# A change to a kernel

A Trainium2 kernel in raw Bass. Each change is traced through the code before it is run; then its result is given, and at the end why.

## The inputs

The reference program's inputs, by name, type and shape:

~~~text
x: float32 [12500, 128]
src: int32 [200000]
dst: int32 [200000]
edge_attr_64: float32 [200000, 64]
L0_gnn_W1: float32 [256, 128]
L0_gnn_b1: float32 [128]
L0_gnn_W2: float32 [128, 1]
L0_gnn_b2: float32 [1]
L0_gnn_Wl: float32 [128, 128]
L0_gnn_bl: float32 [128]
L1_gnn_W1: float32 [320, 128]
L1_gnn_b1: float32 [128]
L1_gnn_ln_g: float32 [128]
L1_gnn_ln_b: float32 [128]
L1_gnn_W2: float32 [128, 128]
L1_gnn_b2: float32 [128]
L1_gnn_gate_w: float32 [64, 1]
L1_gnn_gate_b: float32 [1]
L1_gnn_W_ih: float32 [384, 128]
L1_gnn_b_ih: float32 [384]
L1_gnn_W_hh: float32 [384, 128]
L1_gnn_b_hh: float32 [384]
~~~

## The kernel

This version passes the check below. Parts that the changes do not touch are left out, as marked.

~~~python
from contextlib import ExitStack, contextmanager
import concourse.bass as bass
from concourse import mybir
from concourse.alu_op_type import AluOpType as ALU
ACT = mybir.ActivationFunctionType
F32 = mybir.dt.float32
BF16 = mybir.dt.bfloat16
I32 = mybir.dt.int32
I16 = mybir.dt.int16
P = 128
N = 12500
E = 200000
D = 128
DE = 64
# ... lines 15 to 18 left out
STEPS = BLOCKS * P
G = 8
R = 4
GROUPS = STEPS // G
# ... lines 23 to 33 left out
        ap, engines=(engine,), min_val=0, max_val=most,
# ... lines 35 to 39 left out
    def sem(name):
        held.append(nc.alloc_semaphore(name))
        return held[-1]
# ... lines 43 to 85 left out
def weights_work(nc, s, ins, ctx, turn):
    sb = lambda name, shape, dt: ctx.enter_context(nc.sbuf_tensor(name, shape, dt))
    sem = s.sem
    raw = sb("w1_raw", [P, 4, D], F32)
    total = sb("w1_total", [P, 4], F32)
    mean = sb("w1_mean", [P, 4], F32)
    w2 = sb("w2_raw", [P, D], F32)
    wih, whh = sb("wih_raw", [P, 3, D], F32), sb("whh_raw", [P, 3, D], F32)
# ... lines 94 to 106 left out
    def load(sp):
# ... lines 108 to 114 left out
        sp.dma_start(whh[:, :, :], ins["L1_gnn_W_hh"].rearrange("(j p) d -> p j d", p=P)).then_inc(w_in, 16)
# ... lines 116 to 120 left out
    def store(sp):
# ... lines 122 to 125 left out
        sp.dma_start(s.wfold[:, :], fold[:, :]).then_inc(rows_out, 16)
        sp.dma_start(s.whh[:, :], whhT[:, :]).then_inc(rows_out, 16)
# ... lines 128 to 146 left out
    def centre(dve):
        dve.wait_ge(w_in, 16 * 11)
        dve.reduce_sum(total[:, :], raw[:, :, :], axis=mybir.AxisListType.X).then_inc(chain, 1)
        dve.wait_ge(chain, 1)
        dve.tensor_scalar(mean[:, :], total[:, :], 1.0 / D, None, ALU.mult).then_inc(chain, 1)
# ... lines 152 to 180 left out
def sort_plan():
# ... lines 182 to 197 left out
    plan, total, at = [], 2, 0
    for e in passes:
# ... lines 200 to 202 left out
        total, at = total + adds, left
    return plan
def sorted_at():
    _, before, adds, _, left = sort_plan()[-1]
# ... lines 207 to 214 left out
    for n, (e, before, adds, at, left) in enumerate(sort_plan()):
# ... lines 216 to 248 left out
    for e, before, adds, at, left in sort_plan():
# ... lines 250 to 262 left out
    for e, before, adds, at, left in sort_plan():
# ... lines 264 to 270 left out
def prepare_stage(nc, s, ins):
    with ExitStack() as ctx:
        sb = lambda name, shape, dt: ctx.enter_context(nc.sbuf_tensor(name, shape, dt))
        sem = s.sem
# ... lines 275 to 282 left out
        xT = sb("xT", [P, 2, 2 * P], F32)
# ... lines 284 to 301 left out
        with nc.Block() as block:
            @block.sync
            def _(sp):
# ... lines 305 to 325 left out
                sp.dma_start(s.bx[0:N, D:2 * D], ins["x"][:, :]).then_inc(x_copied, 16)
# ... lines 327 to 363 left out
            def _(act):
                def products(first, end):
                    for i in range(first, end):
                        if i < NG:
# ... lines 368 to 370 left out
                            nc.scalar.copy(xT[:, i % 2, :], xtp[:, i % 2, 0:2]).then_inc(xT_evac, 1)
# ... lines 372 to 440 left out
def regroup_stage(nc, s, ins):
    with ExitStack() as ctx:
        sb = lambda name, shape, dt: ctx.enter_context(nc.sbuf_tensor(name, shape, dt))
        sem = s.sem
# ... lines 445 to 450 left out
        counted, flag_made, edges_in = sem("falls_counted_up"), sem("flag_made"), sem("edges_again")
        numbered, keyed, key_out = sem("numbered"), sem("keyed"), sem("key_out")
# ... lines 453 to 459 left out
        with nc.Block() as block:
            @block.sync
            def _(sp):
                with sp.If(unsorted(sp, mybir.EngineType.SP)):
# ... lines 464 to 473 left out
                    with sp.Fori(0, CHUNKS - 1) as c:
                        sp.dma_start(edge[:, :], s.order[bass.ds(c * P, P), :]).then_inc(edge_in, 16)
                        sp.wait_ge(fetched, c * 32 + 32)
                        sp.sem_inc(go_sp, 1)
                        sp.dma_start(flat[bass.ds(c * P, P), :], key[:, :]).then_inc(moved, 16)
                        sp.dma_start(s.grouped_features[bass.ds(c * P, P), :], features[:, :]).then_inc(moved, 16)
# ... lines 480 to 487 left out
            def _(pool):
                with pool.If(unsorted(pool, mybir.EngineType.Pool)):
                    nc.gpsimd.iota(number[:, :], [[1, EC]], base=BASE, channel_multiplier=EC).then_inc(numbered, 1)
                    pool.wait_ge(key_out, 16)
                    with pool.Fori(0, CHUNKS) as c:
                        pool.wait_ge(edge_in, c * 16 + 16)
                        pool.sem_inc(go_pool, 1)
                        for rows, table in ((key, s.edge_key), (features, ins["edge_attr_64"])):
                            pool.indirect_dma_start(
                                out=rows[:, :], out_offset=None, in_=table[:, :],
                                in_offset=bass.IndirectOffsetOnAxis(ap=edge[:, 0:1], axis=0),
# ... lines 499 to 534 left out
def schedule_stage(nc, s):
    LAYERS = (0, 1)
    OFFSET = 2048
    with ExitStack() as ctx:
        def sb(name, shape, dt):
            return [ctx.enter_context(nc.sbuf_tensor(f"{name}_{l}", shape, dt)) for l in LAYERS]
        def sem(name):
            return [s.sem(f"{name}_{l}") for l in LAYERS]
# ... lines 543 to 549 left out
        before, smaller = sb("before", [TILES, TILES], F32), sb("smaller", [TILES, TILES], F32)
# ... lines 551 to 556 left out
        columns = sb("columns_sb", [P, GROUPS + 2, 2, G], I32)
# ... lines 558 to 568 left out
        counted = ctx.enter_context(nc.psum_tensor("counted", [P, 4, 512], F32))
# ... lines 570 to 580 left out
        chunk_made, tiles_made, made, stored = sem("chunk_made"), sem("tiles_made"), sem("made"), sem("stored")
# ... lines 582 to 589 left out
        rows_in = [[s.sem(f"rows_in{l}_{n}") for n in range(len(quads))] for l in LAYERS]
        with nc.Block() as block:
            @block.sync
            def _(sp):
# ... lines 594 to 608 left out
                def columns_out(l):
                    sp.wait_ge(made[l], 2 * len(quads) + 1)
                    sp.dma_start(s.columns[l][:, :, :, :], columns[l][:, :, :, :]).then_inc(stored[l], 16)
# ... lines 612 to 625 left out
            def _(pool):
                for l, keys in enumerate((s.keys0, s.keys1)):
                    pool.wait_ge(chunk_made[l], 1)
                    for b in range(BLOCKS):
                        pool.indirect_dma_start(
# ... lines 631 to 636 stand in the diff
                    pe.wait_ge(ended_made[l], 1)
                    for side_of in range(2):
                        for j in range(BLOCKS):
                            last = nc.tensor.matmul(few[l][0:TILES, side_of:side_of + 1],
                                                    ended[l][:, j, 1 - side_of:1 - side_of + TILES],
# ... lines 642 to 662 left out
                def count_steps(l):
                    if l:
                        pe.wait_ge(made[0], 2 * len(quads) + 1)
# ... lines 666 to 669 left out
                def turn_keys(l, quad):
                    b, e = quads[quad]
                    n = l * len(quads) + quad
                    pe.wait_ge(rows_in[l][quad], 16 * (e - b))
# ... lines 674 to 696 left out
            def _(dve):
# ... lines 698 to 701 left out
                for l in LAYERS:
                    dve.memset(ended[l][:, :, 0:1], 0.0)
                    dve.memset(columns[l][:, 0:2, 1, :], 0)
                    dve.memset(columns[l][:, GROUPS:GROUPS + 2, :, :], 0).then_inc(made[l], 1)
# ... lines 706 to 776 left out
                def place_tiles(l):
# ... lines 778 to 803 left out
                    dve.reduce_max(most[l][:, :, :], mids[l][:, :, :], axis=mybir.AxisListType.X).then_inc(sides[l], 1)
# ... lines 805 to 807 left out
                def split_keys(l, quad):
# ... lines 809 to 821 left out
                    dve.tensor_scalar(columns[l][:, groups, 0, :],
                                      stepkey[l].bitcast(I32)[:, cut].rearrange("p (g k) -> p g k", k=G), LOW, None,
                                      ALU.bitwise_and).then_inc(made[l], 1)
# ... lines 825 to 830 left out
                    dve.wait_ge(made[l], 1)
                    behind = slice(groups.start + 1 + l, groups.stop + 1 + l)
                    dve.scalar_tensor_tensor(
                        columns[l].bitcast(F32)[:, behind, 1, :],
                        counted[:, quad, 0:(e - b) * P].rearrange("p (g k) -> p g k", k=G), -float(P),
                        side[l][:, cut].rearrange("p (g k) -> p g k", k=G), ALU.mult, ALU.add).then_inc(made[l], 1)
# ... lines 837 to 856 left out
START0, START1 = 19, 18
# ... lines 858 to 861 left out
def loop_slots(engine, steps, nodes, last):
# ... lines 863 to 880 left out
    for g in range(GROUPS, last + 1):
        steps(g, g % R, g // R)
        nodes(g, g % R, g // R)
def most_tiles(g, most):
    if isinstance(g, int):
        return 0 if g < THREE else 3 if g < TWO else 2
    return most
def pair_at(start, q, o, phase):
# ... lines 889 to 891 left out
    if isinstance(i, int) and not 0 <= i < PAIRS:
        return None
    return i
def later(i, n):
    return not isinstance(i, int) or i >= n
def has(g, back):
    return not isinstance(g, int) or 0 <= g - back < GROUPS
def used(g, n):
    return not isinstance(g, int) or g >= n
def layer0_stage(nc, s, ins):
    W = D + 1
    LAST = START0 + 4 * (PAIRS - 1) + 15
    with ExitStack() as ctx:
        sb = lambda name, shape, dt: ctx.enter_context(nc.sbuf_tensor(name, shape, dt))
        ps = lambda name, shape, dt: ctx.enter_context(nc.psum_tensor(name, shape, dt))
# ... lines 907 to 913 stand in the diff
        off, off_made = sb("off", [P, G * P], F32), sem("off_made")
        logit = sb("logit", [P, 2, G], F32)
        sig = sb("sig", [P, 2, G], F32)
        mask = sb("mask", [P, 2, G], F32)
# ... lines 918 to 920 left out
        pre = ps("pre", [P, G, D], F32)
        out = ps("scattered", [P, 3, 512], F32)
        fixed = ps("fixed", [P, 2, D], F32)
        lane, weight = fixed[:, 0, :], fixed[:, 1, :]
        fixed_made = sem("fixed_made")
        slot = [(k // 3, (k % 3) * W) for k in range(G)]
# ... lines 927 to 933 stand in the diff
        issue, act_go, sp_go, dve_go = sem("issue"), sem("act_go"), sem("sp_go"), sem("dve_go")
        tile_order = sb("order_row", [1, TILES], I16)
        step_rows = sb("step_rows0", [2, STEPS], I16)
        tile_of, in_bank = step_rows[0:1, :], step_rows[1:2, :]
        few_tiles = sb("few_tiles0", [1, 3 * GROUPS], I16)
        acc = s.acc
        wl, bias = sb("wl", [P, D], F32), sb("bias_rows", [P, 2, D], F32)
# ... lines 941 to 959 left out
        def tile_pair(engine, i):
            if isinstance(i, int) and i == PAIRS - 1:
                return load_values(nc, engine, tile_order[0:1, 2 * i:2 * i + 1], TILES - 2) + (TILES - 1,)
            return load_values(nc, engine, tile_order[0:1, bass.ds(i * 2, 2)], TILES - 2)
        with nc.Block() as block:
            @block.sync
            def _(sp):
                def load_cols(g, q):
                    sp.dma_start(cols[q][:, :, :].rearrange("p a k -> p (a k)"),
                                 s.columns[0].rearrange("p g a k -> p (g a k)")[:, bass.ds(g * (2 * G), 2 * G)]
                                 ).then_inc(cols_in[q], 16)
                def load_spread(g, q):
                    row = s.place_rows[0].rearrange("s e -> (s e)").rearrange("(a n) -> a n", a=1)
                    sp.dma_start(spread[q][:, :], row[:, bass.ds(g * (G * P), G * P)].to_broadcast([P, G * P])
                                 ).then_inc(spread_in[q], 16)
                def rows_of(table, tile, last_one):
                    if last_one:
                        return table[(TILES - 1) * P:N, :]
                    return table[bass.ds(tile * P, P), :]
                def load_x(i, there, done, padded):
                    tiles = tile_pair(mybir.EngineType.SP, i)
                    for t in range(2):
                        last_one = isinstance(i, int) and i == PAIRS - 1 and t == 1
# ... lines 983 to 985 left out
                        sp.dma_start(there[rows, t, :], rows_of(ins["x"], tiles[t], last_one)).then_inc(done, 16)
                def store_tiles(i, table, made, done):
                    tiles = tile_pair(mybir.EngineType.SP, i)
                    for t in range(2):
                        tile = tiles[t] * P
                        there = table[tile:tile + P, :] if isinstance(tile, int) else table[bass.ds(tile, P), :]
                        sp.dma_start(there, made[:, t, :]).then_inc(done, 16)
# ... lines 993 to 1006 left out
                sp.dma_start(bias[:, :, :].rearrange("p a d -> p (a d)"),
                             s.plain_rows[:, 0:2 * D].to_broadcast([P, 2 * D])).then_inc(w_in, 16)
                next1 = s.layer1
                for there, table in ((next1.tile_of, s.tile_of[1]), (next1.edge_of, s.edge_of),
                                     (next1.tile_order[:, :], s.tile_order[1]), (next1.in_bank, s.place_in_bank[1]),
                                     (next1.few_tiles[:, :], s.few_tiles[1])):
                    sp.dma_start(there, table[:, :]).then_inc(next1.steps_in, 16)
# ... lines 1014 to 1018 left out
                for side in range(2):
                    there = slice(side * DE, (side + 1) * DE)
                    sp.dma_start(next1.w1e2[there, side, 0:D], s.w1e[:, :]).then_inc(next1.w_in, 16)
                    sp.dma_start(next1.w1e2[there, side, D:W], ins["L1_gnn_gate_w"]).then_inc(next1.w_in, 16)
                sp.dma_start(next1.wfold[:, :], s.wfold[:, :]).then_inc(next1.w_in, 16)
                sp.dma_start(next1.whh[:, :], s.whh[:, :]).then_inc(next1.w_in, 16)
                sp.dma_start(next1.bias[:, :], s.row_parts[:, 4 * D:8 * D]).then_inc(next1.w_in, 16)
# ... lines 1026 to 1031 stand in the diff
                        sp.sem_inc(sp_go, 1)
                        if used(g, R + 1):
                            sp.wait_ge(hotw_made, (o - 1) * (2 * R) + 2 * q)
                            sp.sem_inc(sp_go, 1)
                        load_cols(g, q)
# ... lines 1037 to 1040 left out
                def nodes(g, q, o):
                    i = pair_at(START0, q, o, 2)
                    if i is not None:
                        if later(i, 1):
# ... lines 1045 to 1048 left out
                    if i is not None:
                        if later(i, 1):
# ... lines 1051 to 1073 left out
            def _(pool):
                for q in range(R):
                    nc.gpsimd.memset(bx[q][:, :, 2 * D:2 * D + 1], 1.0).then_inc(zeroed, 1)
                def gather(q):
                    for k in range(G):
                        pool.indirect_dma_start(
# ... lines 1080 to 1086 stand in the diff
                    for q in range(R):
                        pool.wait_ge(cols_in[q], o * 16 + 16)
                        pool.wait_ge(scattered, (o - 1) * (3 * R) + 3 * q + 3)
                        pool.sem_inc(issue, 1)
                        gather(q)
# ... lines 1092 to 1096 left out
            def _(pe):
# ... lines 1098 to 1100 left out
                def steps(g, q, o, early=False, most=0):
                    if has(g, 0):
                        par = q % 2
                        tiles = load_values(nc, mybir.EngineType.PE, tile_of[0:1, bass.ds(g * G, G)], TILES - 1)
                    folds = most_tiles(g - 1, most) if has(g, 1) else 0
                    if folds:
                        places = load_values(nc, mybir.EngineType.PE, in_bank[0:1, bass.ds((g - 1) * G, G)], 2 * W)
                    if has(g, 0):
                        pe.wait_ge(hotT_made, g + 1)
                        for half in range(2):
                            if used(g, 1):
                                pe.wait_ge(pre_used, g * 2 + half - 1)
                            for k in range(4 * half, 4 * half + 4):
                                last = nc.tensor.matmul(pre[:, k, :], hotT[par][:, k * P:(k + 1) * P],
                                                        s.near[:, bass.ds(tiles[k], 1), :], start=True, stop=True)
                            last.then_inc(pre_made, 1)
                    if folds:
                        v = (q - 1) % R
                        pe.wait_ge(added, max(g - 2, THREE) * G if isinstance(g, int) else g * G - 2 * G)
                        for k in range(G):
                            if k % 4 == 0:
                                pe.wait_ge(hotw_made, g * 2 + k // 4 - 1)
                            there = out[:, v % 2, 0:W] if k == 0 else out[:, v % 2, bass.ds(places[k], W)]
                            last = nc.tensor.matmul(there, hotw[v % 2][:, k, :], bx[v][:, k, D:D + W],
                                                    start=(k == 0), stop=(k == G - 1))
                        last.then_inc(scattered, 3)
                    elif has(g, 1):
                        v = (q - 1) % R
                        for k in range(G):
                            bank, at = slot[k]
# ... lines 1131 to 1134 left out
                            last = nc.tensor.matmul(out[:, bank, at:at + W], hotw[v % 2][:, k, :],
                                                    bx[v][:, k, D:D + W], start=True, stop=True)
                            if k in (2, 5, 7):
                                last.then_inc(scattered, 1)
                def nodes(g, q, o):
                    i = pair_at(START0, q, o, 2)
                    if i is not None:
                        pe.wait_ge(mixed_made, i + 1)
                        if later(i, 1):
# ... lines 1144 to 1171 left out
            def _(act):
# ... lines 1173 to 1175 left out
                def steps(g, q, o, early=False, most=0):
                    par, other = q % 2, 1 - q % 2
                    if has(g, 0):
# ... lines 1179 to 1182 left out
                        nc.scalar.activation(off[:, :], spread[q][:, :], ACT.Square,
                                             bias=s.minus_part[:, 0:1]).then_inc(off_made, 1)
# ... lines 1185 to 1190 left out
                    if has(g, 1):
# ... lines 1192 to 1195 left out
                        nc.scalar.activation(sig[:, other, :], logit[:, other, :], ACT.Sigmoid,
                                             bias=b2[:, 0:1]).then_inc(sig_made, 1)
# ... lines 1198 to 1201 left out
                        nc.scalar.activation(mask[:, other, :], sig[:, other, :], ACT.Identity,
                                             bias=tiny[:, 0:1]).then_inc(mask_made, 1)
                def nodes(g, q, o):
# ... lines 1205 to 1224 left out
                    if i is not None:
# ... lines 1226 to 1229 left out
                        nc.scalar.activation(std[:, :], mv[:, :, 1], ACT.Sqrt,
                                             bias=eps[:, 0:1]).then_inc(std_made, 1)
# ... lines 1232 to 1248 left out
            def _(dve):
# ... lines 1250 to 1252 left out
                dve.memset(acc[:, :, 0:W], 0.0).then_inc(zeroed, 1)
# ... lines 1254 to 1259 left out
                def steps(g, q, o, early=False, most=0):
                    par, other = q % 2, 1 - q % 2
                    v = (q - 1) % R
                    if has(g, 1):
                        dve.wait_ge(rows_in[v], o * (16 * G) + (0 if q == 0 else 16 * G))
                        if used(g, 2):
                            dve.wait_ge(dotted, g - 1)
                        for half in range(2):
                            dve.wait_ge(pre_made, g * 2 + half - 1)
                            cut = slice(4 * half, 4 * half + 4)
                            dve.tensor_tensor(h[:, cut, :], pre[:, cut, :], bx[v][:, cut, 0:D],
                                              ALU.add).then_inc(pre_used, 1)
                        if used(g, 3):
                            dve.wait_ge(sig_made, g - 2)
                        for half in range(2):
                            dve.wait_ge(pre_used, g * 2 + half - 1)
# ... lines 1276 to 1281 left out
                    if folds:
# ... lines 1283 to 1286 left out
                        for place, tile in zip((0, 2 * W, W), tiles):
                            there = acc[:, bass.ds(tile, 1), 0:W]
                            dve.tensor_tensor(there, there, out[:, q % 2:q % 2 + 1, place:place + W],
                                              ALU.add).then_inc(added, G // 2 if folds == 2 else 2 if place == W else 3)
                    elif adds:
                        tiles = load_values(nc, mybir.EngineType.DVE, tile_of[0:1, bass.ds((g - 2) * G, G)], TILES - 1)
                    if has(g, 1):
                        dve.wait_ge(cols_in[q], o * 16 + 16)
                        dve.wait_ge(mask_made, g)
                    for k in range(G):
                        if adds:
                            bank, at = slot[k]
                            if at == 0:
                                dve.wait_ge(scattered, g * 3 + bank - 5)
                            if used(g, 3) or k:
                                dve.wait_ge(added, g * G - 2 * G + k)
                            there = acc[:, bass.ds(tiles[k], 1), 0:W]
# ... lines 1304 to 1312 left out
                def nodes(g, q, o):
                    i = pair_at(START0, q, o, 5)
                    if i is not None:
# ... lines 1316 to 1319 left out
                        dve.tensor_tensor(y[:, :, :], y_ps.rearrange("p (t d) -> p t d", t=2),
                                          bias[:, 0:1, :].to_broadcast([P, 2, D]), ALU.add).then_inc(y_read, 1)
# ... lines 1322 to 1355 left out
                    if j is not None:
# ... lines 1357 to 1360 left out
                        dve.tensor_tensor(c[:, :, :], cd_ps[:, :, 0:D],
                                          bias[:, 1:2, :].to_broadcast([P, 2, D]), ALU.add).then_inc(c_made, 1)
                    if i is not None:
                        dve.wait_ge(rstd_made, i + 1)
                        if later(i, 1):
# ... lines 1366 to 1373 left out
                    if i is not None:
                        tiles = tile_pair(mybir.EngineType.DVE, i)
                        dve.wait_ge(added, min(g - 1, GROUPS) * G if isinstance(g, int) else g * G - G)
                        if later(i, 1):
# ... lines 1378 to 1380 left out
                        for t in range(2):
                            last = dve.tensor_copy(sums[:, t:t + 1, :], acc[:, bass.ds(tiles[t], 1), D:W])
# ... lines 1383 to 1395 left out
def layer1_early(nc, late):
    early = Shared()
    sb = lambda name, shape, dt: late.enter_context(nc.sbuf_tensor(name, shape, dt))
    sem = lambda name: late.enter_context(nc.semaphore(name))
    rows = sb("step_rows1", [3, STEPS], I16)
    early.tile_of, early.edge_of, early.in_bank = rows[0:1, :], rows[1:2, :], rows[2:3, :]
    early.few_tiles, early.tile_order = sb("few_tiles1", [1, 3 * GROUPS], I16), sb("order_row1", [1, TILES], I16)
    early.w1e2 = sb("w1e2", [P, 2, D + 1], F32)
    early.ln_g, early.neg_b, early.gb = (sb(n, [P, w], F32) for n, w in (("ln_g", D), ("neg_b", D), ("neg_gate_b", 1)))
    early.wfold, early.whh = sb("wfold_sb", [P, 3 * D], F32), sb("whh_sb", [P, 3 * D], F32)
    early.bias, early.fold_row = sb("gru_bias", [3, 4 * D], BF16), sb("fold_row", [P, 4 * D], F32)
    early.steps_in, early.w_in, early.clear = sem("steps1_in"), sem("w1_in"), sem("w1_clear")
    return early
def layer1_stage(nc, s, ins, result):
    W = D + 1
    LAST = START1 + 4 * (PAIRS - 1) + 17
    with ExitStack() as ctx:
        sb = lambda name, shape, dt: ctx.enter_context(nc.sbuf_tensor(name, shape, dt))
        ps = lambda name, shape, dt: ctx.enter_context(nc.psum_tensor(name, shape, dt))
        sem = s.sem
        early = s.layer1
        tile_of, edge_of, in_bank = early.tile_of, early.edge_of, early.in_bank
# ... lines 1418 to 1424 stand in the diff
        w1e2 = early.w1e2
        hotw = [sb(f"hotw1_{i}", [P, G, P], F32) for i in range(2)]
        h = [sb(f"h1_{i}", [P, G, W], F32) for i in range(2)]
        z = [sb(f"z{i}", [P, G, W], F32) for i in range(2)]
# ... lines 1429 to 1434 left out
        pre = ps("pre1", [P, 3, 512], F32)
        out = ps("scattered1", [P, 3, 512], F32)
        w_in, zeroed, steps_in, negated = early.w_in, sem("zeroed1"), early.steps_in, sem("negated")
        cols_in = [sem(f"cols1_in{q}") for q in range(R)]
        spread_in = [sem(f"spread1_in{q}") for q in range(2)]
        rows_in = [sem(f"c_in{q}") for q in range(R)]
        ef_in = [sem(f"ef_in{q}") for q in range(R)]
        hotT_made, ef_turned, efT_made = sem("hotT1_made"), sem("ef_turned"), sem("efT_made")
        pre_made, pre_used, gate_read = sem("pre1_made"), sem("pre1_used"), sem("gate_read")
# ... lines 1444 to 1451 left out
        slot = [(k // 3, (k % 3) * W) for k in range(G)]
        thirds = ((0, 3), (3, 6), (6, 8))
        wfold, whh, bias, fold_row = early.wfold, early.whh, early.bias, early.fold_row
        ones = sb("ones_three", [3, P], BF16)
        sums, aggT, xT = ([sb(f"{n}{t}", [P, P], F32) for t in range(2)] for n in ("sums", "aggT", "xT"))
        gru_in = sb("gru_in", [P, 2, 4 * D], F32)
# ... lines 1458 to 1462 left out
        gru = ps("gru", [P, 4 * D], F32)
# ... lines 1464 to 1472 left out
        def one_tile(engine, i, t):
            if isinstance(i, int) and i == PAIRS - 1 and t == 1:
                return TILES - 1
            r = i * 2 + t
            return load_values(nc, engine, tile_order[0:1, bass.ds(r, 1)], TILES - 2)[0]
        def tile_at(start, q, o, phase):
            for t in range(2):
                i = pair_at(start, q, o, phase + 2 * t)
# ... lines 1481 to 1486 stand in the diff
                def load_cols(g, q):
                    sp.dma_start(cols[q][:, :, :].rearrange("p a k -> p (a k)"),
                                 s.columns[1].rearrange("p g a k -> p (g a k)")[:, bass.ds(g * (2 * G), 2 * G)]
                                 ).then_inc(cols_in[q], 16)
                def load_spread(g, q):
                    row = s.place_rows[1].rearrange("s e -> (s e)").rearrange("(a n) -> a n", a=1)
                    sp.dma_start(spread[q % 2][:, :], row[:, bass.ds(g * (G * P), G * P)].to_broadcast([P, G * P])
# ... lines 1494 to 1499 left out
                def load_features(g, q, features):
                    edges = load_values(nc, mybir.EngineType.SP, edge_of[0:1, bass.ds(g * G, G)], (E - P) // 64)
                    for k in range(G):
                        sp.dma_start(ef[q][:, k, :],
                                     features[bass.ds(edges[k] * 64, P), :]).then_inc(ef_in[q], 16)
                def rows_at(table, tile):
                    return table[tile * P:tile * P + P, :] if isinstance(tile, int) else table[bass.ds(tile * P, P), :]
                def nodes(g, q, o):
                    i, t = tile_at(START1, q, o, 2)
                    if i is not None:
                        tile = one_tile(mybir.EngineType.SP, i, t)
                        if later(i, 1):
                            sp.wait_ge(gru_made, i * 2 + t - 1)
                            sp.sem_inc(sp_go, 1)
                        sp.dma_start(xT[t][:, :], rows_at(s.x1T, tile)).then_inc(xT_in[t], 16)
                    i = pair_at(START1, q, o, 8)
                    if i is not None:
                        tiles = [one_tile(mybir.EngineType.SP, i, t) for t in range(2)]
                        if later(i, 1):
# ... lines 1519 to 1522 left out
                    i = pair_at(START1, q, o, 17)
                    if i is not None:
# ... lines 1525 to 1527 left out
                        for t in range(2):
                            if isinstance(tiles[t], int):
# ... lines 1530 to 1533 left out
                def load_all(features):
# ... lines 1535 to 1539 left out
                    def steps(g, q, o, early=False, most=0):
                        if used(g, R) and (has(g, 0) or has(g, 2)):
                            sp.wait_ge(rows_in[q], o * (16 * G))
# ... lines 1543 to 1562 left out
            def _(pool):
                for i in range(2):
                    nc.gpsimd.memset(z[i][:, :, D:W], 1.0).then_inc(zeroed, 1)
                for q in range(R):
                    nc.gpsimd.memset(crows[q][:, :, D:W], 0.0).then_inc(zeroed, 1)
                def gather(q):
                    for k in range(G):
                        pool.indirect_dma_start(
                            out=crows[q][:, k, 0:D], out_offset=None, in_=s.c[:, :],
                            in_offset=bass.IndirectOffsetOnAxis(ap=cols[q][:, 0, k:k + 1], axis=0),
                        ).then_inc(rows_in[q], 16)
                for q in range(R):
                    pool.wait_ge(cols_in[q], 16)
                    gather(q)
                with pool.Fori(1, BODIES) as o:
                    for q in range(R):
                        pool.wait_ge(cols_in[q], o * 16 + 16)
                        pool.wait_ge(pre_used, (o - 1) * (3 * R) + 3 * q + 3)
# ... lines 1581 to 1583 left out
            def _(pe):
# ... lines 1585 to 1588 left out
                def turn_sums(q, o):
                    i, t = tile_at(START1, q, o, 2)
                    if i is not None:
                        pe.wait_ge(sums_made, i * 2 + t + 1)
                        pe.wait_ge(efT_made, min(o * R + q + 1, GROUPS) if isinstance(o, int) else o * R + q + 1)
                        nc.tensor.transpose(efT_ps[:, 0, :], sums[t][:, :], s.ident_f[:, :]).then_inc(T_made, 1)
                def steps(g, q, o, early=False, most=0):
                    if has(g, 0):
# ... lines 1597 to 1599 left out
                        i, t = tile_at(START1, (q - 1) % R, o - (1 if q == 0 else 0), 2)
# ... lines 1601 to 1607 left out
                    if has(g, 1):
                        par = (q - 1) % 2
                        tiles = load_values(nc, mybir.EngineType.PE, tile_of[0:1, bass.ds((g - 1) * G, G)], TILES - 1)
                        pe.wait_ge(efT_made, g)
                        pe.wait_ge(hotT_made, g)
                        for b, (first, end) in enumerate(thirds):
                            if used(g, 2):
                                pe.wait_ge(pre_used, g * 3 + b - 5)
                            for k in range(first, end):
                                at = slot[k][1]
                                nc.tensor.matmul(pre[:, b, at:at + W], efT[par][:, k // 2, :],
                                                 w1e2[:, k % 2, :], start=True, stop=False)
                                last = nc.tensor.matmul(pre[:, b, at:at + D], hotT[par][:, k * P:(k + 1) * P],
                                                        s.near[:, bass.ds(tiles[k], 1), :], start=False, stop=True)
                            last.then_inc(pre_made, 1)
                    folds = most_tiles(g - 3, most) if has(g, 3) else 0
                    if folds:
                        places = load_values(nc, mybir.EngineType.PE, in_bank[0:1, bass.ds((g - 3) * G, G)], 2 * W)
                    if not early:
                        turn_sums(q, o)
                    if folds:
                        par = (q - 3) % 2
                        pe.wait_ge(added, max(g - 4, THREE) * G + 1 if isinstance(g, int) else g * G - 4 * G + 1)
                        for k in range(G):
# ... lines 1632 to 1634 left out
                            there = out[:, par, 0:W] if k == 0 else out[:, par, bass.ds(places[k], W)]
                            last = nc.tensor.matmul(there, hotw[par][:, k, :], z[par][:, k, :],
                                                    start=(k == 0), stop=(k == G - 1))
                        last.then_inc(scattered, 3)
                    elif has(g, 3):
                        par = (q - 3) % 2
                        for k in range(G):
# ... lines 1642 to 1644 left out
                            bank, at = slot[k]
                            if used(g, 4) and at == 0:
                                pe.wait_ge(added, (g - 4) * G + min(k + 3, G) + 1)
                            last = nc.tensor.matmul(out[:, bank, at:at + W], hotw[par][:, k, :], z[par][:, k, :],
                                                    start=True, stop=True)
                            if k in (2, 5, 7):
                                last.then_inc(scattered, 1)
                def nodes(g, q, o):
                    i, t = tile_at(START1, q, o, 3)
# ... lines 1654 to 1665 stand in the diff
            def _(act):
                act.preload_act_table_set("natural_log_exp_and_others")
                act.wait_ge(negated, 2)
                act.wait_ge(steps_in, 80)
                def steps(g, q, o, early=False, most=0):
                    par, other = q % 2, 1 - q % 2
                    if has(g, 0):
                        act.wait_ge(ef_turned, g + 1)
                        if used(g, 2):
                            act.wait_ge(pre_used, g * 3 - 3)
# ... lines 1676 to 1681 left out
                        nc.scalar.activation(off[:, :], spread[q % 2][:, :], ACT.Square,
                                             bias=s.minus_part[:, 0:1]).then_inc(off_made, 1)
                        act.wait_ge(off_made, g + 1)
                        act.sem_inc(act_go, 1)
                        nc.scalar.activation(hotT[par][:, :], off[:, :], ACT.Relu, bias=s.one[:, 0:1],
                                             scale=-1.0).then_inc(hotT_made, 1)
                    if has(g, 1):
                        act.wait_ge(pre_used, g * 3)
# ... lines 1690 to 1692 left out
                        nc.scalar.activation(eg[:, other, :], h[other][:, :, D], ACT.Exp,
                                             bias=gb[:, 0:1], scale=-1.0).then_inc(gate_read, 1)
                    i, t = tile_at(START1, q, o, 2)
                    if i is not None and not early:
                        act.wait_ge(T_made, i * 2 + t + 1)
                        if later(i, 1):
                            act.wait_ge(gru_made, i * 2 + t - 1)
                        act.sem_inc(act_go, 1)
                        nc.scalar.copy(aggT[t][:, :], efT_ps[:, 0, :]).then_inc(T_evac, 1)
                    if has(g, 1):
# ... lines 1703 to 1712 left out
                        nc.scalar.activation(lnv[:, other, :], ss[:, other, :], ACT.Ln, bias=eps[:, 0:1],
# ... lines 1714 to 1720 left out
                def nodes(g, q, o):
                    i, t = tile_at(START1, q, o, 1)
                    if i is not None:
                        tile = one_tile(mybir.EngineType.Activation, i, t)
                        act.wait_ge(added, min(g - 3, GROUPS) * G + 1 if isinstance(g, int) else g * G - 3 * G + 1)
# ... lines 1726 to 1728 left out
                        there = acc[:, tile:tile + 1, 0:D] if isinstance(tile, int) else acc[:, bass.ds(tile, 1), 0:D]
                        nc.scalar.copy(sums[t][:, :], there).then_inc(sums_made, 1)
                    i = pair_at(START1, q, o, 7)
                    if i is not None:
# ... lines 1733 to 1737 left out
                        nc.scalar.activation(rz[:, :, :], gru_in[:, :, 0:2 * D], ACT.Sigmoid).then_inc(gates_up, 1)
# ... lines 1739 to 1748 left out
                    if i is not None:
# ... lines 1750 to 1753 left out
                        nc.scalar.activation(g_lnv[:, :], mv[:, :, 1], ACT.Ln, bias=eps[:, 0:1]).then_inc(g_ln_made, 1)
# ... lines 1755 to 1761 left out
            def _(dve):
                dve.memset(eps[:, :], 1e-5)
                dve.memset(ones[:, :], 1.0).then_inc(ones_made, 1)
                dve.memset(acc[:, :, 0:W], 0.0).then_inc(added, 1)
# ... lines 1766 to 1775 left out
                def steps(g, q, o, early=False, most=0):
# ... lines 1777 to 1785 left out
                    if has(g, 1):
                        p1 = (q - 1) % R
                        dve.wait_ge(rows_in[p1], o * (16 * G) + (0 if q == 0 else 16 * G))
# ... lines 1789 to 1792 left out
                        for b, (first, end) in enumerate(thirds):
                            dve.wait_ge(pre_made, g * 3 + b - 2)
                            made = pre[:, b, 0:(end - first) * W].rearrange("p (k d) -> p k d", d=W)
                            dve.tensor_tensor(h[other][:, first:end, :], made, crows[p1][:, first:end, :],
                                              ALU.add).then_inc(pre_used, 1)
# ... lines 1798 to 1806 left out
                    for k in range(G):
# ... lines 1808 to 1812 left out
                        if adds:
                            bank, at = slot[k]
                            if at == 0:
                                dve.wait_ge(scattered, g * 3 + bank - 8)
# ... lines 1817 to 1825 left out
                    if has(g, 2):
                        dve.wait_ge(cols_in[q], o * 16 + 16)
# ... lines 1828 to 1835 left out
                    if folds:
                        dve.wait_ge(scattered, (g - 2) * 3)
                        dve.wait_ge(added, (g - 3) * G + 1)
                        for first, tile in zip((0, 2 * W, W), tiles):
                            place = acc[:, bass.ds(tile, 1), 0:W]
                            dve.tensor_tensor(place, place, out[:, par1:par1 + 1, first:first + W],
                                              ALU.add).then_inc(added, G // 2 if folds == 2 else 2 if first == W else 3)
# ... lines 1843 to 1849 left out
                def nodes(g, q, o):
                    i = pair_at(START1, q, o, 12)
                    if i is not None:
                        dve.wait_ge(new_made, i + 1)
                        if later(i, 1):
# ... lines 1855 to 1870 left out
                    i = pair_at(START1, q, o, 8)
                    if i is not None:
                        dve.wait_ge(gates_up, i + 1)
                        dve.wait_ge(xb_in, i * 32 + 32)
                        if later(i, 1):
# ... lines 1876 to 1878 left out
                        dve.tensor_tensor(t1[:, :, :], rz[:, :, 0:D], gru_in[:, :, 3 * D:4 * D],
# ... lines 1880 to 1884 left out
                        dve.tensor_tensor(t2[:, :, :], t1[:, :, :], gru_in[:, :, 2 * D:3 * D],
# ... lines 1886 to 1888 left out
                    i, t = tile_at(START1, q, o, 4)
                    if i is not None:
                        tile = one_tile(mybir.EngineType.DVE, i, t)
                        dve.wait_ge(gru_made, i * 2 + t + 1)
                        if later(i, 1):
                            dve.wait_ge(t2_made, i)
# ... lines 1895 to 1901 stand in the diff
                        dve.wait_ge(g_rstd_made, i + 1)
                        if later(i, 1):
                            dve.wait_ge(o_out, i * 32)
                        dve.sem_inc(dve_go, 1)
                        for t in range(2):
# ... lines 1907 to 1913 left out
def program(nc, ins, out):
    with ExitStack() as ctx:
        s = Shared()
        sb = lambda name, shape, dt: ctx.enter_context(nc.sbuf_tensor(name, shape, dt))
        sem = lambda name: ctx.enter_context(nc.semaphore(name))
# ... lines 1919 to 1923 left out
        s.few_tiles = [nc.dram_tensor(f"few_tiles_row{l}", (1, 3 * GROUPS), I16).ap() for l in range(2)]
        s.tile_order = [nc.dram_tensor(f"tile_order{l}", (1, TILES), I16).ap() for l in range(2)]
        s.edge_of = nc.dram_tensor("edge_of", (1, STEPS), I16).ap()
        s.columns = [nc.dram_tensor(f"columns{l}", (P, GROUPS + 2, 2, G), I32).ap() for l in range(2)]
# ... lines 1928 to 1933 left out
        s.order = nc.dram_tensor("order", (KEYROWS * P, 1), I32).ap()
        s.grouped_features = nc.dram_tensor("grouped_features", (E, DE), F32).ap()
        s.bx = nc.dram_tensor("bx", (N, 2 * D), F32).ap()
        s.x1 = nc.dram_tensor("x1", (TILES * P, D), F32).ap()
        s.x1T = nc.dram_tensor("x1_turned", (TILES * P, P), F32).ap()
        s.c = nc.dram_tensor("c", (TILES * P, D), F32).ap()
        s.near = sb("near", [P, TILES, D], F32)
        s.w1cd, s.w1e = sb("w1cd", [P, 2 * D], F32), sb("w1e", [DE, D], F32)
# ... lines 1942 to 1947 stand in the diff
            s.lane_i, s.part_i = brief("lane_i", [P, P], I32), brief("part_i", [P, P], I32)
            s.lane_f, s.part_f = brief("lane_f", [P, P], F32), brief("part_f", [P, P], F32)
            s.ones_b = brief("ones_b", [P, P], BF16)
            s.src_i, s.dst_i, s.edges_in = brief("src_i", [P, EC], I32), brief("dst_i", [P, EC], I32), s.sem("edges_in")
# ... lines 1952 to 1959 left out
        with ExitStack() as late:
            s.acc = late.enter_context(nc.sbuf_tensor("acc", [P, TILES + 2, D + 1], F32))
# ... lines 1962 to 1981 left out
~~~

## The check

Each version is built for the chip and then run in the instruction-level simulator with its race detector on. The run must end, and the outputs must be finite and agree with the reference within bounds. A version can fail by a data race, a semaphore race, a deadlock, NaN or inf, wrong values, a read of memory that it has not written, or a refusal by the build. The simulator fills memory that was never written with NaN and refuses most reads of bytes that still belong to an earlier tile.

## Change 1, to the kernel above

~~~diff
--- before.py
+++ after.py
@@ -631,6 +631,12 @@
                             out=rows[l][:, b, :], out_offset=None, in_=keys[:, :],
                             in_offset=bass.IndirectOffsetOnAxis(ap=chunk_of[l][:, b:b + 1], axis=0),
                         ).then_inc(rows_in[l][b // 4], 16)
+                pool.wait_ge(made[0], 2)
+                for k in range(G):
+                    pool.indirect_dma_start(
+                        out=s.first_rows[:, k, 0:2 * D], out_offset=None, in_=s.bx[:, :],
+                        in_offset=bass.IndirectOffsetOnAxis(ap=columns[0][:, 0, 0, k:k + 1], axis=0),
+                    ).then_inc(s.first_in, 16)
             @block.tensor
             def _(pe):
                 def count(l):
@@ -907,7 +913,7 @@
         sem = s.sem
         cols = [sb(f"cols{q}", [P, 2, G], I32) for q in range(R)]
         spread = [sb(f"spread{q}", [P, G * P], BF16) for q in range(R)]
-        bx = [sb(f"bxrows{q}", [P, G, 2 * D + 1], F32) for q in range(R)]
+        bx = [s.first_rows] + [sb(f"bxrows{q}", [P, G, 2 * D + 1], F32) for q in range(1, R)]
         hotT = [sb(f"hotT{i}", [P, G * P], F32) for i in range(2)]
         hotw = [sb(f"hotw{i}", [P, G, P], F32) for i in range(2)]
         h = sb("h", [P, G, D], F32)
@@ -927,7 +933,7 @@
         w_in, zeroed, steps_in = sem("w2_in"), sem("zeroed"), sem("steps_in")
         cols_in = [sem(f"cols_in{q}") for q in range(R)]
         spread_in = [sem(f"spread_in{q}") for q in range(R)]
-        rows_in = [sem(f"bx_in{q}") for q in range(R)]
+        rows_in = [s.first_in] + [sem(f"bx_in{q}") for q in range(1, R)]
         hotT_made, pre_made, pre_used, dotted = sem("hotT_made"), sem("pre_made"), sem("pre_used"), sem("dotted")
         sig_made, mask_made, hotw_made = sem("sig_made"), sem("mask_made"), sem("hotw_made")
         scattered, added = sem("scattered_up"), sem("added")
@@ -1026,6 +1032,7 @@
                 sp.dma_start(next1.fold_row[:, :],
                              s.plain_rows[:, 2 * D:6 * D].to_broadcast([P, 4 * D])).then_inc(next1.w_in, 16)
                 sp.wait_ge(steps_in, 64)
+                sp.wait_ge(cols_in[0], 16)
                 def steps(g, q, o, early=False, most=0):
                     if used(g, R) and (has(g, 0) or has(g, 1)):
                         sp.wait_ge(rows_in[q], o * (16 * G))
@@ -1080,7 +1087,7 @@
                             out=bx[q][:, k, 0:2 * D], out_offset=None, in_=s.bx[:, :],
                             in_offset=bass.IndirectOffsetOnAxis(ap=cols[q][:, 0, k:k + 1], axis=0),
                         ).then_inc(rows_in[q], 16)
-                for q in range(R):
+                for q in range(1, R):
                     pool.wait_ge(cols_in[q], 16)
                     gather(q)
                 with pool.Fori(1, BODIES) as o:
@@ -1418,7 +1425,8 @@
         few_tiles, tile_order = early.few_tiles, early.tile_order
         cols = [sb(f"cols1_{q}", [P, 2, G], I32) for q in range(R)]
         spread = [sb(f"spread1_{q}", [P, G * P], BF16) for q in range(2)]
-        crows = [sb(f"crows{q}", [P, G, W], F32) for q in range(R)]
+        again = s.first_rows[:, :, :].rearrange("p k d -> p (k d)")[:, 0:G * W].rearrange("p (k d) -> p k d", d=W)
+        crows = [again] + [sb(f"crows{q}", [P, G, W], F32) for q in range(1, R)]
         ef = [sb(f"ef{q}", [P, G, DE], F32) for q in range(R)]
         hotT = [sb(f"hotT1_{i}", [P, G * P], F32) for i in range(2)]
         efT = [sb(f"efT{i}", [P, G // 2, P], F32) for i in range(2)]
@@ -1481,6 +1489,10 @@
                 if i is not None:
                     return i, t
             return None, 0
+        def gru_bank(i, t):
+            if not isinstance(i, int) or START1 + 4 * i + 3 + 2 * t <= GROUPS + 1:
+                return 0
+            return 1 + (i * 2 + t) % 3
         with nc.Block() as block:
             @block.sync
             def _(sp):
@@ -1654,12 +1666,16 @@
                     if i is not None:
                         pe.wait_ge(xT_in[t], i * 16 + 16)
                         pe.wait_ge(T_evac, i * 2 + t + 1)
-                        if later(i, 1) or t:
+                        bank = gru_bank(i, t)
+                        if bank:
+                            pe.wait_ge(pre_used, 3 * GROUPS)
+                        elif later(i, 1) or t:
                             pe.wait_ge(gru_read, i * 2 + t)
-                        nc.tensor.matmul(gru[:, :], ones[:, :], bias[:, :], start=True, stop=False)
-                        nc.tensor.matmul(gru[:, 0:2 * D], xT[t][:, :], whh[:, 0:2 * D], start=False, stop=False)
-                        nc.tensor.matmul(gru[:, 3 * D:4 * D], xT[t][:, :], whh[:, 2 * D:3 * D], start=False, stop=False)
-                        nc.tensor.matmul(gru[:, 0:3 * D], aggT[t][:, :], wfold[:, :],
+                        there = pre[:, bank - 1, :] if bank else gru[:, :]
+                        nc.tensor.matmul(there, ones[:, :], bias[:, :], start=True, stop=False)
+                        nc.tensor.matmul(there[:, 0:2 * D], xT[t][:, :], whh[:, 0:2 * D], start=False, stop=False)
+                        nc.tensor.matmul(there[:, 3 * D:4 * D], xT[t][:, :], whh[:, 2 * D:3 * D], start=False, stop=False)
+                        nc.tensor.matmul(there[:, 0:3 * D], aggT[t][:, :], wfold[:, :],
                                          start=False, stop=True).then_inc(gru_made, 1)
                 loop_slots(pe, steps, nodes, LAST)
             @block.scalar
@@ -1895,7 +1911,9 @@
                             dve.wait_ge(gates_up, i)
                         dve.sem_inc(dve_go, 1)
                         total = acc[:, tile, D:W] if isinstance(tile, int) else acc[:, bass.ds(tile, 1), D:W]
-                        dve.scalar_tensor_tensor(gru_in[:, t, :], fold_row[:, :], total, gru[:, :],
+                        bank = gru_bank(i, t)
+                        dve.scalar_tensor_tensor(gru_in[:, t, :], fold_row[:, :], total,
+                                                 pre[:, bank - 1, :] if bank else gru[:, :],
                                                  ALU.mult, ALU.add).then_inc(gru_read, 1)
                     i = pair_at(START1, q, o, 14)
                     if i is not None:
@@ -1942,6 +1960,8 @@
         s.wfold, s.whh = (nc.dram_tensor(n, (P, 3 * D), F32).ap() for n in ("wfold", "whhT"))
         s.row_parts = nc.dram_tensor("row_parts_table", (3, 10 * D), BF16).ap()
         s.plain_rows = nc.dram_tensor("plain_rows", (1, 6 * D), F32).ap()
+        s.first_rows = sb("bxrows0", [P, G, 2 * D + 1], F32)
+        s.first_in = sem("first_in")
         with ExitStack() as early:
             s.sem = early.enter_context(part_semaphores(nc))
             brief = lambda name, shape, dt: early.enter_context(nc.sbuf_tensor(name, shape, dt))
~~~

### Trace

1. The hunks in order:
 - Schedule stage, Pool: a wait `made[0] >= 2`, then eight gathers from `s.bx` into `s.first_rows`, indices `columns[0][:, 0, 0, k]`, 16 each on `s.first_in`.
 - Layer 0: `bx[0]` becomes `s.first_rows` and `rows_in[0]` becomes `s.first_in`.
 - Layer 0, SP: a new wait `cols_in[0] >= 16`.
 - Layer 0, Pool: the opening gathers run for q = 1..3.
 - Layer 1: `crows[0]` becomes a view of `s.first_rows`.
 - Layer 1: `gru_bank` is new. PE writes gate sums to `gru` or to a bank of `pre`, with a wait on `pre_used` in place of `gru_read`. DVE reads the same place.
 - Program: `s.first_rows` [P, 8, 257] F32 and `s.first_in` are new.

2. Does `made[0] >= 2` cover the indices? The memset of `columns[l][:, GROUPS:...]` gives 1. The next printed increment is the `bitwise_and` write of `columns[l][:, groups, 0, :]` in `split_keys`, giving 2 for the first quad. The total `2 * len(quads) + 1` agrees with one memset and two increments a quad. All come from DVE in program order. Group 0 lies in quad 0; the calling order is left out. The later writes touch other groups or side 1, and the memset of `[:, 0:2, 1, :]` is also side 1. Index bytes are therefore ready and stay unchanged.

3. Can that Pool wait block a cycle? Pool has issued the key gathers of both layers before it. DVE's quad 0 needs `rows_in[0][0]`, which those gathers supply. Nothing printed makes DVE or PE wait for `first_in` in this stage, so there is no cycle.

4. Is `s.bx` complete? It is filled in the prepare stage, whose block ended two stages earlier. The waits on its stores are left out. Local semaphores such as `x_copied` belong to that stage, so its output is expected to be settled there.

5. No printed line waits for `first_in` before the schedule stage frees `columns`. Can layer 0 overwrite indices still in use? The Trainium skill's DMA page says the GpSimd cores compute the descriptors of such a DMA, so the indices are consumed by Pool's side and not by the later row movement. These gathers are issued after the first quad, with the remaining quads of both layers still to do. What the block's end drains is not printed. This leaves a residual risk: a detector that holds the index read open to DMA completion would see an unordered overwrite. The destination itself is program-wide and never freed.

6. Layer 0 memset against the gather in flight: the memset writes element 256 of each 257, while the gather writes 0:256. The bytes are disjoint, and for q = 1..3 the same pair also has no wait between them. DVE waits `rows_in[0] >= 128` at g=1 (o=0, q=1, v=0: 0 + 128) before reading `bx[0][..0:D]`.

7. Counts on `first_in`: 128 from the schedule stage, then 128 per body from o=1, so g=5 (o=1, q=1, v=0) waits 256. SP at g=4 waits 128. Pool's second gather waits `cols_in[0] >= 32`, and the load that gives 32 follows SP's wait, so no other increment can meet 128. The semaphore is not one of a stage's, so it survives the stage change.

8. `cols[0]` was formerly protected by `rows_in[0]`, since gather 0 had waited for its load. Now the first gather does not read `cols[0]`. The second load at g=4 needs the first load finished: `sp.wait_ge(cols_in[0], 16)` does that. Does DVE read group 0's `cols[0]`? Its reading begins at has(g, 1), from `cols_in[q]` with q=1, because `behind` shifts side values by one group. `cols[0]` is next needed at g=4 with value 32. At g=5, SP's wait `hotw_made >= 2` still protects `cols[1]`. That hazard closes.

9. Reuse of `bx[0]` at o=1 waits `scattered >= 3`, which follows group 0's scatter reading `bx[0]`; DVE's reading precedes it through `pre_used` and the hot weights. Unchanged in strength.

10. Layer 1 view: G·W = 8·129 = 1032 elements, inside 2056. The merge of k and d is contiguous. Column `D:W` is set to 0.0 by `memset(crows[q][:, :, D:W], 0.0)` and 0:D is gathered, so every element read is written. The layer 0 readers are in an earlier block.

11. Space: program-wide growth is 8224 bytes, but layer 0 gives back 8224, and layer 1 gives back 8·129·4 = 4128, a net 4096. The schedule stage grows by 8224; its total cannot be formed from the printed lines.

12. `gru_bank`: with n = 2i + t, PE works at slot 18 + 4i + 3 + 2t = 21 + 2n. In the symbolic loop slots are below GROUPS, giving 0. DVE works at 22 + 2n. If PE was symbolic and DVE's i is an int, 21 + 2n is below GROUPS, so it also gets 0. At PE slots GROUPS and GROUPS+1 both get 0. From GROUPS+2 both compute 1 + n % 3. Both sides agree.

13. Are the `pre` banks idle? PE's last `pre` matmuls are in step GROUPS, and `pre_used >= 3 * GROUPS` covers DVE's last read. A bank holds 512 fp32, exactly 4·D; each bank gets one group with start=True on its first matmul. `pre[:, bank-1, :]` is one PSUM input for DVE beside SBUF operands, as `gru` was.

14. The removed `gru_read >= n` wait: PE's write of tile n reuses the bank of n-3 and would need `gru_read >= n-2` on PE. Which line supplies it? PE waits `T_evac >= n+1`. ACT makes that copy in steps of slot 20 + 2n, after all its nodes up to slot 19 + 2n. ACT's Sigmoid of pair i is at slot 25 + 4i and reads `gru_in`, so it must follow `gru_read >= 2i+2`; its exact wait is left out. For n = 2m: 25 + 4i <= 19 + 4m gives i = m-2, hence 2m-2 = n-2. For n = 2m+1: i = m-1, hence 2m = n-1. Both suffice, the even case with no margin.

15. PE writing n while DVE reads n-1 or n-2 hits other banks, so no PSUM conflict. `xT` and `aggT` reloads wait on `gru_made >= n-1`, unaffected. `efT_ps` reuse by the next `turn_sums` rests on the `T_evac` wait in the preceding node, also kept.

16. Weighing: the riskiest new access is the reuse of the `pre` banks, closed by `pe.wait_ge(pre_used, 3 * GROUPS)`. The open point is the lifetime of `columns` under the gather's index read, possible rather than certain. The forecast is a pass, with a data race as the main alternative.

Verdict before the run: it passes the check (chance of passing: 66 in 100).

### Result

The version passed the check. It also gave the right result on a Trainium2 chip.

## Why change 1 passed

A near version failed with a data race:

~~~text
RaceCondition: Single-core race (core 0)
WRITE(cols0) without proper synchronization with prior op WRITE(cols0) that updates cols_in0 to 16, but this WRITE only waited on cols_in0 >= 0 since its last clear or decrement (112 increments before that are not counted). Both are SDMA packets (numbered per (queue, engine) ring, over the whole run, in the order their producers registered them): prior is packets on HWDGE queue of SP (qSPDynamicHW) engines 0,1,2,3,4,5,6,7,8,9,10,11,12,13,14,15 (#147 on engine 0); current is packets on HWDGE queue of SP (qSPDynamicHW) engines 0,1,2,3,4,5,6,7,8,9,10,11,12,13,14,15 (#179 on engine 0): same ring ( [cut]
[cut]
~~~

From that version to this one:

~~~diff
--- before.py
+++ after.py
@@ -934,5 +934,5 @@
         cols_in = [sem(f"cols_in{q}") for q in range(R)]
         spread_in = [sem(f"spread_in{q}") for q in range(R)]
-        rows_in = [sem(f"bx_in{q}") for q in range(R)]
+        rows_in = [s.first_in] + [sem(f"bx_in{q}") for q in range(1, R)]
         hotT_made, pre_made, pre_used, dotted = sem("hotT_made"), sem("pre_made"), sem("pre_used"), sem("dotted")
         sig_made, mask_made, hotw_made = sem("sig_made"), sem("mask_made"), sem("hotw_made")
@@ -1033,4 +1033,5 @@
                              s.plain_rows[:, 2 * D:6 * D].to_broadcast([P, 4 * D])).then_inc(next1.w_in, 16)
                 sp.wait_ge(steps_in, 64)
+                sp.wait_ge(cols_in[0], 16)
                 def steps(g, q, o, early=False, most=0):
                     if used(g, R) and (has(g, 0) or has(g, 1)):
@@ -1087,6 +1088,4 @@
                             in_offset=bass.IndirectOffsetOnAxis(ap=cols[q][:, 0, k:k + 1], axis=0),
                         ).then_inc(rows_in[q], 16)
-                pool.wait_ge(s.first_in, 16 * G)
-                pool.sem_inc(rows_in[0], 16 * G)
                 for q in range(1, R):
                     pool.wait_ge(cols_in[q], 16)
~~~

The easiest place to break is the reload of `cols[0]` at g = 4. In the kernel before the change, SP's `sp.wait_ge(rows_in[q], o * (16 * G))` for q = 0, o = 1 waited for 128. Those increments came from gathers that Pool issued only after `pool.wait_ge(cols_in[q], 16)`, so 128 implied that the first load of `cols[0]` had landed.

The first gather now takes its indices from `columns[0]` in the schedule stage. The count 128 therefore says nothing about that load.

The near version met 128 with `pool.wait_ge(s.first_in, 16 * G)` and `pool.sem_inc(rows_in[0], 16 * G)`. Its message names two SDMA writes of `cols0`, the later one having waited only for `cols_in0 >= 0`. This version uses `s.first_in` directly as `rows_in[0]`, which alone would leave the same hole. `sp.wait_ge(cols_in[0], 16)` closes it before any reload is issued.

The deciding rule comes from the message and the Trainium skill's DMA page: a DMA's write is not ordered after an earlier DMA's write, even on the same engine or queue, and once the first one's full completion increment has arrived, its data has landed. Slots 1 to 3 keep their protection through Pool's waits.

The trace in hindsight. The forecast was right. Step 8 decided it: "`cols[0]` was formerly protected by `rows_in[0]`", closed by `sp.wait_ge(cols_in[0], 16)`. That is the hole which the near version's message shows.

The recount gives 128 at g = 4, 256 at g = 5, `hotw_made` 2 at g = 5, and the `gru_read` bounds n-2 and n-1 of step 14.

Step 2 rested on an unprinted calling order, step 4 on unprinted waits for the `s.bx` stores, and step 14 on the Sigmoid's unprinted wait. Step 5's doubt about the life of `columns` and step 11's unformed total for the schedule stage are settled for this version by the check. The chip's right result agrees with both.

To carry over. When a gather is moved ahead and no longer reads a staging buffer, list the reloads of that buffer that relied on the gather's completion count, and check that each still waits for the earlier load's own semaphore, directly or through another engine's wait for it, since a DMA's write is not ordered after an earlier DMA's write on one queue.
